# A change to a kernel

A Trainium2 kernel in raw Bass. Each change is traced through the code before it is run; then its result is given, and at the end why.

## The inputs

From the reference program:

~~~python
kernel_name = 'mk_gnn_preln_d4_gnn_r8_3beef2'
~~~

The reference program's inputs, by name, type and shape:

~~~text
x: float32 [6250, 64]
src: int32 [200000]
dst: int32 [200000]
edge_attr_16: float32 [200000, 16]
edge_attr_64: float32 [200000, 64]
L0_gnn_W_l: float32 [64, 64]
L0_gnn_b_l: float32 [64]
L0_gnn_W_r: float32 [64, 64]
L0_gnn_b_r: float32 [64]
L0_gnn_W_e: float32 [16, 64]
L0_gnn_att: float32 [4, 16]
L0_gnn_bias: float32 [64]
L0_gnn_gamma: float32 [64]
L0_gnn_beta: float32 [64]
L1_gnn_W1: float32 [64, 64]
L1_gnn_W2: float32 [64, 64]
L1_gnn_W3: float32 [64, 64]
L1_gnn_W4: float32 [64, 1]
L2_gnn_M_W: float32 [64, 128]
L2_gnn_M_b: float32 [64]
L2_gnn_U_W: float32 [64, 128]
L2_gnn_U_b: float32 [64]
L3_gnn_W: float32 [64, 64]
L3_gnn_b: float32 [64]
~~~

## The kernel

This version passes the check below. Parts that the changes do not touch are left out, as marked.

~~~python
from contextlib import ExitStack
import concourse.bass as bass
from concourse import mybir
F32 = mybir.dt.float32
BF16 = mybir.dt.bfloat16
I32 = mybir.dt.int32
F16 = mybir.dt.float16
ALU = mybir.AluOpType
ACT = mybir.ActivationFunctionType
AX_X = mybir.AxisListType.X
P = 128
D = 64
N = 6250
NT = (N + P - 1) // P
NP = NT * P
E = 200000
HEADS, C = 4, 16
G = 8
NCH = 1568
EP = NCH * P
NG = NCH // G
PAD = NP - 1
WIN = 8
HI = P // WIN
LO = NP // HI
NW = NP // WIN
ITEMS = NCH + NW - 1
IT = (ITEMS + P - 1) // P
CH = 2
CI = 1176
CJ = 6
CB = 7
SLOTS = (6, 6, 6, 4, 6, 6, 4, 4)
CR = 7
NI = CH * CI
BIG = 3.0e38
GB, GQ = 28, 7
NQ = GB // GQ
# ... lines 39 to 41 left out
ZW = 1056
ZB = 14
# ... lines 44 to 46 left out
CP, CQ = 112, NCH // 112
ROUND = 1.5 * 2.0 ** 23
PT7 = 7
PIECE = NT // PT7
# ... lines 51 to 53 left out
    def __init__(self, eng, sem, base=0):
        self.eng, self.sem, self.base, self.n = eng, sem, base, 0
# ... lines 56 to 63 left out
def wait_reuse(eng, sem, value):
    if not (isinstance(value, int) and value == 0):
        eng.wait_ge(sem, value)
class Stage:
# ... lines 68 to 79 left out
    def sb(self, name, shape, dt=F32):
        return self.ctx.enter_context(self.nc.sbuf_tensor(f"{self.name}_{name}", shape, dt))
    def ps(self, name, shape, dt=F32):
        return self.ctx.enter_context(self.nc.psum_tensor(f"{self.name}_{name}", shape, dt))
    def sem(self, name):
        self.sems.append(self.ctx.enter_context(self.nc.semaphore(f"{self.name}_{name}")))
        return self.sems[-1]
# ... lines 87 to 90 left out
def spread(ap, shape):
    return ap.to_broadcast(shape)
def constants(nc, g, top):
    g.ident = top.sb("ident", [P, P])
# ... lines 95 to 147 left out
        step = InOrder(dve, s_dve)
# ... lines 149 to 162 left out
def node_table(nc, g, name, src, w, width, bias_row, outs, norm=True, after=None, beside=None):
    with Stage(nc, name) as st:
# ... lines 165 to 167 left out
        pt = [st.ps(f"pt{k}", [P, 512]) for k in range(2)]
        pw = [st.ps(f"pw{k}", [P, 512]) for k in range(2)]
        s_ln, s_act, s_h = st.sem("ln"), st.sem("act"), st.sem("h")
        s_w, s_one, s_t, s_tc, s_m, s_mc, s_o = (st.sem(k) for k in ("w", "one", "t", "tc", "m", "mc", "o"))
# ... lines 172 to 185 left out
        with st.block() as block:
# ... lines 187 to 202 left out
            def _(pe):
# ... lines 204 to 211 left out
                pe.wait_ge(s_one, 1)
# ... lines 213 to 247 left out
class Degrees:
    J, R, HALF = 28, 2, NCH // 2
    def __init__(self, nc, g, st, part):
        self.nc, self.g, self.part = nc, g, part
        J, R = self.J, self.R
# ... lines 253 to 256 left out
        self.ohl = [st.sb(f"dgohl{k}", [P, J // 2, P, 2], BF16) for k in range(R)]
# ... lines 258 to 260 left out
    def load(self, sp):
# ... lines 262 to 264 left out
        v, g, J, R = self.nc.vector, self.g, self.J, self.R
        step = InOrder(dve, self.s_x)
# ... lines 267 to 290 left out
        J, R = self.J, self.R
# ... lines 292 to 301 left out
def segment_ends(nc, g, top):
# ... lines 303 to 310 left out
    with Stage(nc, "ends") as st:
# ... lines 312 to 320 left out
        rows = st.sb("rows", [P, NT, W2], I32)
# ... lines 322 to 329 left out
        s_d, s_g = st.sem("d"), st.gather_sem(g, "rows")
        s_cl, s_ci, s_oh, s_h, s_hc, s_p = (st.sem(k) for k in ("cl", "ci", "oh", "h", "hc", "p"))
        with st.block() as block:
            @block.vector
            def _(dve):
# ... lines 335 to 339 left out
                for (w, lo_i, lo, hi, ohl, ohh, H, cum, ps, pp), x in zip(hist, (g.last_c, key)):
# ... lines 341 to 344 left out
                    for oh, n, y in ((ohl, P, lo), (ohh, w, hi)):
                        v.tensor_tensor(oh[:, :, :], spread(g.count[0:CP, 0:n].unsqueeze(1), [CP, CQ, n]),
                                        spread(y[:, :].unsqueeze(2), [CP, CQ, n]), ALU.is_equal).then_inc(s_oh, 1)
                for k, (w, lo_i, lo, hi, ohl, ohh, H, cum, ps, pp) in enumerate(hist):
                    dve.wait_ge(s_h, k + 1)
                    v.tensor_copy(H[:, :], ps[:, 0:w]).then_inc(s_hc, 1)
                for k, (w, lo_i, lo, hi, ohl, ohh, H, cum, ps, pp) in enumerate(hist):
# ... lines 352 to 357 left out
                    if k == 0:
                        step(v.tensor_copy(cli[:, :], cl[:, :]))
                        dve.sem_inc(s_cl, 1)
# ... lines 361 to 377 left out
            def _(pool):
                nc.gpsimd.iota(ci[:, :], [[1, CQ]], base=0, channel_multiplier=CQ).then_inc(s_ci, 1)
                nc.gpsimd.iota(icol[:, :], [[P, IT]], base=0, channel_multiplier=1).then_inc(s_ci, 1)
                nc.gpsimd.iota(dump_i[:, :], [[CP, CQ]], base=NP, channel_multiplier=1).then_inc(s_ci, 1)
# ... lines 382 to 422 left out
def expand_rows(nc, g, st, res):
    TB = NCH // 14
# ... lines 425 to 431 left out
    with st.block() as block:
        @block.sync
        def _(sp):
            degrees.load(sp)
            sp.wait_ge(g.s_zero, 16 * (ZR + 2))
            sp.sem_inc(s_ix, 1)
# ... lines 438 to 455 left out
        def _(pool):
            for b in range(14):
                nc.gpsimd.indirect_dma_start(out=tail[:, b, :], out_offset=None, in_=g.tab_r,
                                             in_offset=bass.IndirectOffsetOnAxis(ap=g.next_c[:, 0, b:b + 1], axis=0))\
# ... lines 460 to 462 left out
            for t in range(NT):
                nc.gpsimd.indirect_dma_start(out=g.xe, in_=res[:, t, D:2 * D], in_offset=None,
                                             out_offset=bass.IndirectOffsetOnAxis(ap=sc_row[:, t:t + 1], axis=0))\
# ... lines 466 to 468 left out
def turns(eng, n, turn):
    turn(0)
    with eng.Fori(1, n - 1) as i:
        turn(i)
# ... lines 473 to 478 stand in the diff
    TURNS = NBT // R
    LAST = NBT - 1
    with Stage(nc, "att") as st:
        dst = st.sb("dst", [P, NCH])
        we = st.sb("we", [GQ * 16, GQ * D])
        att = st.sb("att", [P, D])
        c_row2 = st.sb("c_row2", [P, P, 2], F16)
        c_lo2 = st.sb("c_lo2", [P, LO, 2], F16)
        acc = [[st.sb(f"acc{c}_{b}", [P, LO], BF16) for b in range(CR)] for c in range(CH)]
        msg = st.sb("msg", [P, GB, W0])
        with Stage(nc, "attc") as sc:
            dst_i = sc.sb("dst_i", [P, NCH], I32)
            c_lo_i = sc.sb("c_lo_i", [P, LO], I32)
            s_c, s_k, s_one, s_io = (sc.sem(k) for k in ("c", "k", "one", "io"))
            with sc.block() as block:
                @block.sync
                def _(sp):
                    sp.dma_start(dst_i[:, :], g.d["dst_cols"]).then_inc(s_c, 16)
                    sp.dma_start(att[:, :], g.d["L0_att"].partition_broadcast(P)).then_inc(s_c, 16)
                    sp.wait_ge(s_one, 1)
                    for j in range(GQ):
                        sp.dma_start(we[j * 16:(j + 1) * 16, j * D:(j + 1) * D], g.d["L0_W_e"]).then_inc(s_c, 16)
                    sp.wait_ge(s_c, 32 + 16 * GQ)
                    sp.sem_inc(s_k, 1)
                @block.gpsimd
                def _(pool):
                    nc.gpsimd.iota(c_lo_i[:, :], [[1, LO]], base=0, channel_multiplier=0).then_inc(s_io, 1)
                @block.vector
                def _(dve):
                    nc.vector.memset(we[:, :], 0.0).then_inc(s_one, 1)
                    nc.vector.memset(msg[:, :, :], 1.0).then_inc(s_one, 1)
                    for c in range(CH):
                        nc.vector.memset(acc[c][CR - 1][:, :], 0.0).then_inc(s_one, 1)
                    dve.wait_ge(s_io, 1)
                    for k in range(2):
                        nc.vector.tensor_copy(c_lo2[:, :, k], c_lo_i[:, :]).then_inc(s_one, 1)
                        nc.vector.tensor_copy(c_row2[:, :, k], g.count[:, :]).then_inc(s_one, 1)
                    dve.wait_ge(s_k, 1)
                    nc.vector.tensor_copy(dst[:, :], dst_i[:, :]).then_inc(s_one, 1)
        ix = [st.sb(f"ix{s}", [P, GB], I32) for s in range(R)]
        ends = st.sb("ends", [GH, P + 2], I32)
        dall = [st.sb(f"dall{k}", [P, GQ, P], I32) for k in range(NQ)]
        ea = [st.sb(f"ea{k}", [GQ * 16, P]) for k in range(NQ)]
        xe = [st.sb(f"xe{k}", [P, GQ, D]) for k in range(NQ)]
        S = [st.sb(f"S{s}", [P, GB, P]) for s in range(R)]
        gl = [st.sb(f"gl{s}", [P, GB, D]) for s in range(R)]
        t1 = st.sb("t1", [P, GQ, D])
        t2 = st.sb("t2", [P, GQ, D])
        L = [st.sb(f"L{s}", [P, HEADS, GB]) for s in range(R)]
        apart = st.sb("apart", [GH, P + 1])
        fw = st.sb("fw", [GH, P])
        top_ = st.sb("top", [GH, P])
        ex = st.sb("ex", [GH, P])
        xb = st.sb("xb", [P, 2 * GH])
        o = [st.sb(f"o{s}", [P, GB, W0 + HEADS]) for s in range(R)]
        ohv = [[st.sb(f"ohv{c}_{h}", [P, CJ, P, 2], BF16) for h in range(2)] for c in range(CH)]
        ohl = [[st.sb(f"ohl{c}_{h}", [P, CJ // 2, LO, 2], BF16) for h in range(2)] for c in range(CH)]
# ... lines 536 to 549 stand in the diff
        s_ea, s_xe = ([st.sem(f"{k}{q}") for q in range(NQ)] for k in ("ea", "xe"))
        s_gl = [[st.gather_sem(g, f"gl{s}{k}") for k in range(NQ)] for s in range(R)]
        s_oh, s_mm, s_acc = ([st.sem(f"{k}{c}") for c in range(CH)] for k in ("oh", "mm", "acc"))
        s_st = [[st.sem(f"st{c}_{b}") for b in range(CR)] for c in range(CH)]
        def known(n, under):
            return isinstance(n, int) and n < under
        with st.block() as block:
            @block.sync
            def _(sp):
                def turn(i):
                    for m in range(CB * CJ):
                        for c in range(CH):
                            row = sp.value_load(g.flush[0:1, bass.ds(i * (CB * CJ) + (c * CI + m), 1)])
                            sp.wait_ge(s_acc[c], i * (CB * CJ) + (m + 1))
                            sp.dma_start(g.A[bass.ds(row, P), :], acc[c][m % CR][:, :],
                                         bounds_check="skip_entire_dma").then_inc(s_st[c][m % CR], 16)
                turns(sp, TURNS, turn)
                for c in range(CH):
                    for b in range(CR):
                        sp.wait_ge(s_st[c][b], 16 * (CI // CR))
            @block.gpsimd
            def _(pool):
                def turn(i):
                    for s in range(R):
                        pool.wait_ge(s_ix[s], i * 16 + 16)
                        for k in range(NQ):
                            if not known(i, 1):
                                pool.wait_ge(s_msg, i * SL + (s * NQ + k + 1 - SL))
                            pool.sem_inc(s_go, 1)
                            for j in range(GQ):
                                c = k * GQ + j
                                nc.gpsimd.indirect_dma_start(
                                    out=gl[s][:, c, :], out_offset=None, in_=g.tab_l,
                                    in_offset=bass.IndirectOffsetOnAxis(ap=ix[s][:, c:c + 1], axis=0))\
                                    .then_inc(s_gl[s][k], 16)
                turns(pool, TURNS, turn)
            @block.tensor
            def _(pe):
                def item(i, t, c, m):
                    n = i * (CB * CJ) + (at0[t] + m)
# ... lines 590 to 601 stand in the diff
                    n = i * SL + t
                    if not known(n, 2):
                        pe.wait_ge(s_t1, n - 1)
                    pe.wait_ge(s_ea[k], i * (16 * R) + (16 * (t // NQ) + 16))
                    nc.tensor.matmul(pl[k % 2][:, 0:GQ * D], ea[k][:, :], we[:, :], start=True, stop=False,
                                     skip_group_check=True)
                    pe.wait_ge(s_S, n + 1)
                    pe.wait_ge(s_xe[k], i * (16 * R) + (16 * (t // NQ) + 16))
                def expand(t, j):
                    k = t % NQ
                    mm = nc.tensor.matmul(pl[k % 2][:, j * D:(j + 1) * D], S[t // NQ][:, k * GQ + j, :], xe[k][:, j, :],
                                          start=False, stop=j == GQ - 1, skip_group_check=True)
                    if j == GQ - 1:
# ... lines 615 to 620 stand in the diff
                    pe.wait_ge(s_exp, b + 1)
                    nc.tensor.transpose(pt[:, P:P + GH], ex[:, :], g.ident[0:GH, 0:GH])
                    nc.tensor.transpose(pt[:, P + GH:P + 2 * GH], top_[:, :], g.ident[0:GH, 0:GH]).then_inc(s_back, 1)
                def sums(b, s, q, js):
                    n = b * NQ + q
                    if js[0] == 0:
                        wait_reuse(pe, s_ev, n)
                        pe.wait_ge(s_exm, b + 1)
                        pe.wait_ge(s_msg, n + 1)
                    for j in js:
                        mm = nc.tensor.matmul(pm[:, j * W0:(j + 1) * W0], S[s][:, q * GQ + j, :],
                                              msg[:, q * GQ + j, :], start=True, stop=True)
                    if js[-1] == GQ - 1:
                        mm.then_inc(s_sum, 1)
                def turn(i):
                    for t in range(SL):
                        s, k = divmod(t, NQ)
                        b = i * R + s
                        first, second = not known(b, 1), not known(b, 2)
                        place = PLACE[SLOTS[t]]
                        for m in range(CJ):
                            if m in place:
                                for c in range(CH):
                                    item(i, t, c, place.index(m))
                            if m == 0:
                                attributes(i, t)
                            expand(t, m)
# ... lines 648 to 657 left out
                turns(pe, TURNS, turn)
# ... lines 659 to 665 left out
            def _(dve):
                v = nc.vector
                def same(i, t):
                    s, k = divmod(t, NQ)
                    n = i * SL + t
# ... lines 671 to 678 stand in the diff
                    n0 = i * (CB * CJ) + (c * CI + at0[t])
                    if not known(i, 1) or t >= 2:
                        dve.wait_ge(s_mm[c], i * (CB * CJ) + (at0[t - 1] if t >= 2 else (-SLOTS[SL - 1], 0)[t]))
                    v.tensor_tensor(ohv[c][h][:, 0:w, :, :], spread(c_row2[:, :, :].unsqueeze(1), [P, w, P, 2]),
                                    spread(g.vals[:, bass.ds(n0, w), :].unsqueeze(2), [P, w, P, 2]), ALU.is_equal)\
                        .then_inc(s_oh[c], 1)
                    v.tensor_tensor(ohl[c][h][:, 0:w // 2, :, :], spread(c_lo2[:, :, :].unsqueeze(1), [P, w // 2, LO, 2]),
                                    spread(g.lo[:, bass.ds(n0, w)].rearrange("p (j two) -> p j two", two=2).unsqueeze(2),
                                           [P, w // 2, LO, 2]), ALU.is_equal).then_inc(s_oh[c], 1)
                def logits(i, n, b, s, k):
                    step = InOrder(dve, s_step, n * 3 + (b * 4 + 4))
                    dve.wait_ge(s_pl, n + 1)
                    dve.wait_ge(s_gl[s][k], i * (16 * GQ) + 16 * GQ)
                    v.tensor_tensor(t1[:, :, :], pl[k % 2][:, 0:GQ * D].rearrange("p (c d) -> p c d", d=D),
                                    gl[s][:, k * GQ:(k + 1) * GQ, :], ALU.add).then_inc(s_t1, 1)
# ... lines 694 to 700 stand in the diff
                    if k == NQ - 1:
                        dve.sem_inc(s_L, 1)
                def softmax(b, n):
                    step = InOrder(dve, s_step, n * 3 + (b * 4 + 4))
                    dve.wait_ge(s_ends, b * (16 * HEADS) + 16 * HEADS)
                    step(v.tensor_tensor(apart[:, :], ends[:, 0:P + 1], ends[:, 1:P + 2], ALU.subtract))
# ... lines 707 to 709 left out
                    step(v.tensor_tensor_scan(fw[:, :], apart[:, 0:P], LT, -BIG, ALU.add, ALU.max))
                    wait_reuse(dve, s_back, b)
                    step(v.tensor_tensor_scan(top_[:, ::-1], apart[:, 1:P + 1][:, ::-1], fw[:, ::-1], -BIG,
                                              ALU.add, ALU.max))
                    v.tensor_tensor(fw[:, :], LT, top_[:, :], ALU.subtract).then_inc(s_sub, 1)
                def messages(b, s):
                    wait_reuse(dve, s_sum, b * NQ)
                    dve.wait_ge(s_xb, b + 1)
                    for k in range(NQ):
# ... lines 719 to 725 stand in the diff
                        s, k = divmod(t, NQ)
                        b = i * R + s
                        same(i, t)
                        for c in range(CH):
                            items(i, t, c)
                        if k == 1 and known(b, 1):
                            v.memset(apart[:, :], 0.0).then_inc(s_step, 4)
                        elif k == 1:
                            softmax(b - 1, i * SL + (t - 1))
                        if k == 2 and not known(b, 1):
                            messages(b - 1, 1 - s)
                        if t:
# ... lines 738 to 743 stand in the diff
                messages(LAST, LAST % R)
            @block.scalar
            def _(act):
                def load_group(n, k, s, i):
                    c0 = n * GQ
                    if not known(n, NQ):
                        act.wait_ge(s_pl, n + (1 - NQ))
                    act.dma_start(ea[k][:, :], g.d["ea16"][bass.ds(c0 * 16, GQ * 16), :]).then_inc(s_ea[k], 16)
                    act.dma_start(xe[k][:, :, :], g.xe[0:EP, :].rearrange("(p c) d -> p c d", p=P)
                                  [:, bass.ds(c0, GQ), :]).then_inc(s_xe[k], 16)
                def load_dst(n, k):
                    c0 = n * GQ
                    if not known(n, NQ):
                        act.wait_ge(s_S, n + (1 - NQ))
                    act.dma_start(dall[k][:, :, :].rearrange("p g e -> p (g e)"),
                                  g.d["dst"][bass.ds(c0 * P, GQ * P)].partition_broadcast(P)).then_inc(s_dall[k], 16)
                def load_index(b, s, done):
                    for k in range(NQ):
                        wait_reuse(act, s_gl[s][k], done)
                    act.dma_start(ix[s][:, :], g.d["src_cols"][:, bass.ds(b * GB, GB)]).then_inc(s_ix[s], 16)
                def load_ends(b):
                    wait_reuse(act, s_sub, b)
                    for h in range(HEADS):
                        act.dma_start(ends[h * GB:(h + 1) * GB, :], g.d["dst_edges"][bass.ds(b * GB, GB), :])\
                            .then_inc(s_ends, 16)
                def weights(b):
                    act.wait_ge(s_sub, b + 1)
                    wait_reuse(act, s_back, b)
                    nc.scalar.activation(ex[:, :], fw[:, :], ACT.Exp).then_inc(s_exp, 1)
                def by_edge(b, s, i):
                    wait_reuse(act, s_msg, b * NQ)
# ... lines 775 to 778 left out
                    act.wait_ge(s_back, b + 1)
                    nc.scalar.activation(xb[:, :], pt[:, P:P + 2 * GH], ACT.Copy).then_inc(s_xb, 1)
                    act.wait_ge(s_xb, b + 1)
                    nc.scalar.activation(msg[:, :, D:D + HEADS], exb, ACT.Copy).then_inc(s_exm, 1)
                    nc.scalar.activation(o[s][:, :, W0:W0 + HEADS], topb, ACT.Copy).then_inc(s_top, 1)
                def keep_sums(b, s, q):
                    act.wait_ge(s_sum, b * NQ + (q + 1))
                    nc.scalar.activation(o[s][:, q * GQ:(q + 1) * GQ, 0:W0],
                                         pm[:, 0:GQ * W0].rearrange("p (c w) -> p c w", w=W0), ACT.Copy).then_inc(s_ev, 1)
                    if q == NQ - 1:
                        act.wait_ge(s_ev, b * NQ + NQ)
                        act.wait_ge(s_top, b + 1)
                        act.dma_start(g.tot0[:, bass.ds(b * GB, GB), :], o[s][:, :, :]).then_inc(s_out[s], 16)
                def count(i, t, c, m):
# ... lines 793 to 799 stand in the diff
                        load_index(1, 1, 0)
                        load_ends(0)
                        for n in range(3):
                            load_dst(n, n)
                            load_group(n, n, 0, 0)
                    final = isinstance(i, int) and i == TURNS - 1
                    for t in range(SL):
                        s, k = divmod(t, NQ)
                        b = i * R + s
                        first, second = not known(b, 1), not known(b, 2)
                        if not (final and t + 3 >= SL):
                            load_dst(i * SL + (t + 3), (k + 3) % NQ)
                        place = PLACE[SLOTS[t]]
                        for m in range(CJ):
                            if m in place:
                                for c in range(CH):
                                    count(i, t, c, place.index(m))
                            if m == 1 and not (final and t + 3 >= SL):
                                load_group(i * SL + (t + 3), (k + 3) % NQ, s, i)
                            if k == 1 and first and m == 4:
                                weights(b - 1)
                            if k == 1 and first and m == 5:
                                by_edge(b - 1, 1 - s, i + (s - 1))
                            if k == 2 and first and m == 3:
                                load_ends(b)
                            if k == 1 and m == 4 and first and not (final and s == 1):
# ... lines 826 to 830 left out
                turns(act, TURNS, turn)
# ... lines 832 to 837 left out
                for s in range(R):
                    act.wait_ge(s_out[s], 16 * TURNS)
        old = st.sb("old", [P, LO], BF16)
        s_old, s_sm, s_join = (st.sem(k) for k in ("old", "sm", "join"))
        with st.block() as block:
            @block.sync
            def _(sp):
                row = sp.value_load(g.joinw[0:1, 0:1], min_val=0, max_val=(NW - 1) * P)
                sp.dma_start(old[:, :], g.A[bass.ds(row, P), :]).then_inc(s_old, 16)
                sp.wait_ge(s_sm, 1)
                sp.dma_start(g.A[bass.ds(row, P), :], old[:, :]).then_inc(s_join, 16)
# ... lines 849 to 854 left out
def sum_chunks(nc, g, name, wb):
    with Stage(nc, name) as st:
        R, RB = 2, 4
        KB, TB = 4, 4
# ... lines 859 to 861 left out
        dst_i = st.sb("dst_i", [P, NCH], I32)
        dst = st.sb("dst", [P, NCH])
# ... lines 864 to 868 left out
        S = [st.sb(f"S{s}", [P, G, P]) for s in range(RB)]
# ... lines 870 to 877 left out
        pt = [st.ps(f"pt{k}", [P, 512]) for k in range(TB)]
        s_c, s_k, s_one, s_go, s_tp, s_tv = (st.sem(k) for k in ("c", "k", "one", "go", "tp", "tv"))
        s_msg, s_mm, s_ev, s_a, s_st, s_mb, s_t1 = (
            [st.sem(f"{k}{s}") for s in range(R)] for k in ("msg", "mm", "ev", "a", "st", "mb", "t1"))
        s_da, s_S, s_out, s_ea, s_ix = ([st.sem(f"{k}{s}") for s in range(RB)] for k in ("da", "S", "out", "ea", "ix"))
# ... lines 883 to 887 left out
        with st.block() as block:
            @block.sync
            def _(sp):
                sp.dma_start(dst_i[:, :], g.d["dst_cols"]).then_inc(s_c, 16)
                sp.dma_start(wbs[:, :], wb).then_inc(s_c, 16)
                sp.wait_ge(s_c, 32)
                sp.sem_inc(s_k, 1)
            @block.vector
            def _(dve):
                nc.vector.tensor_copy(eye[:, :], g.ident[:, :]).then_inc(s_one, 1)
                dve.wait_ge(s_k, 1)
                nc.vector.tensor_copy(dst[:, :], dst_i[:, :]).then_inc(s_one, 1)
# ... lines 900 to 907 left out
        with st.block() as block:
            @block.sync
            def _(sp):
                def body(u, dt, b, n, h):
                    if h == 0:
                        if not (isinstance(dt, int) and dt < 2):
                            sp.wait_ge(s_tp, dt * NK + (-NK))
                        sp.dma_start(a[b][:, :], Arows[bass.ds(dt * P, P), :]).then_inc(s_a[b], 16)
                    for s in range(R):
# ... lines 917 to 919 left out
                        sp.dma_start(ixs[q][:, :], g.d["src_cols"][:, bass.ds(c0, G)]).then_inc(s_ix[q], 16)
                        wait_reuse(sp, s_S[q], dt)
                        sp.dma_start(dall[q][:, :, :].rearrange("p g e -> p (g e)"),
                                     g.d["dst"][bass.ds(c0 * P, G * P)].partition_broadcast(P)).then_inc(s_da[q], 16)
                        wait_earlier(sp, s_mb[s], u)
                        sp.dma_start(ea[q][:, :], g.d["ea64T"][:, bass.ds(c0 * P, G * P)]).then_inc(s_ea[q], 16)
                steps(sp, body)
            @block.vector
            def _(dve):
                def body(u, dt, b, n, h):
                    for s in range(R):
# ... lines 931 to 934 left out
                        nc.vector.tensor_tensor(
                            S[q][:, :, :], dall[q][:, :, :],
                            spread(dst[:, bass.ds(c0, G)].unsqueeze(2), [P, G, P]), ALU.is_equal)\
                            .then_inc(s_S[q], 1)
# ... lines 939 to 944 left out
            def _(pe):
                def body(u, dt, b, n, h):
# ... lines 947 to 963 left out
                    for s in range(R):
                        wait_reuse(pe, s_ev[s], u)
                        pe.wait_ge(s_S[h * R + s], dt + 1)
                        pe.wait_ge(s_msg[s], u + 1)
# ... lines 968 to 973 left out
            def _(act):
                def body(u, dt, b, n, h):
# ... lines 976 to 987 left out
                    for s in range(R):
                        wait_earlier(act, s_mm[s], u)
                        act.wait_ge(s_t1[s], u + 1)
                        nc.scalar.activation(msg[h * R + s][:, :, :], t1[h * R + s][:, :, :], ACT.Relu)\
                            .then_inc(s_msg[s], 1)
                    for s in range(R):
# ... lines 994 to 997 left out
                        nc.scalar.activation(o[q][:, :, :], pm[s][:, :, :], ACT.Copy).then_inc(s_ev[s], 1)
# ... lines 999 to 1006 left out
            def _(pool):
                def body(u, dt, b, n, h):
                    for s in range(R):
# ... lines 1010 to 1012 left out
                        pool.sem_inc(s_go, 1)
# ... lines 1014 to 1021 left out
def combine_chunks(nc, g, name, W, U):
# ... lines 1023 to 1027 left out
    with Stage(nc, name) as st:
# ... lines 1029 to 1036 left out
        pt = [st.ps(f"pt{k}", [P, 512]) for k in range(2)]
        s_l, s_t, s_tc, s_d, s_o = (st.sem(k) for k in ("l", "t", "tc", "d", "o"))
        s_g, s_sc = st.gather_sem(g, "rows"), st.gather_sem(g, "carries")
        s_m = st.sem("m")
        with st.block() as block:
# ... lines 1042 to 1052 left out
            def _(pe):
                pe.wait_ge(s_l, 16)
                for b in range(B):
                    if b >= 2:
                        pe.wait_ge(s_tc, b - 1)
                    nc.tensor.transpose(pt[b % 2][0:W, 0:BP], lrow[:, b, :], g.ident[0:BP, 0:BP]).then_inc(s_t, 1)
# ... lines 1059 to 1064 left out
            def _(dve):
                for b in range(B):
                    dve.wait_ge(s_t, b + 1)
                    nc.vector.tensor_copy(LT[:, b * BP:(b + 1) * BP], pt[b % 2][0:W, 0:BP]).then_inc(s_tc, 1)
# ... lines 1069 to 1073 left out
                for b in range(B):
                    dve.wait_ge(s_t, B + b + 1)
                    nc.vector.tensor_copy(crow[:, b, :], pt[b % 2][0:BP, 0:W]).then_inc(s_tc, 1)
# ... lines 1077 to 1083 left out
            def _(pool):
                def rows(r):
                    for t in r:
                        nc.gpsimd.indirect_dma_start(
                            out=V[:, t, :], out_offset=None, in_=tot,
                            in_offset=bass.IndirectOffsetOnAxis(ap=g.last_row[:, t:t + 1], axis=0)).then_inc(s_g, 16)
                rows(range(FIRST))
                pool.wait_ge(s_tc, 2 * B)
                for b in range(B):
                    nc.gpsimd.indirect_dma_start(
                        out=carries, in_=crow[:, b, :], in_offset=None,
                        out_offset=bass.IndirectOffsetOnAxis(ap=g.carry_to[:, b:b + 1], axis=0)).then_inc(s_sc, 16)
# ... lines 1096 to 1098 left out
def combine_softmax(nc, g, name, U):
# ... lines 1100 to 1105 left out
    with Stage(nc, name) as st:
# ... lines 1107 to 1121 left out
        pt = [st.ps(f"pt{k}", [P, 512]) for k in range(2)]
        s_l, s_t, s_tc, s_d, s_o, s_z, s_a = (st.sem(k) for k in ("l", "t", "tc", "d", "o", "z", "a"))
        s_g, s_sc = st.gather_sem(g, "rows"), st.gather_sem(g, "carries")
        s_m = st.sem("m")
        with st.block() as block:
# ... lines 1127 to 1191 left out
            def _(pool):
                def rows(r):
# ... lines 1194 to 1232 left out
def attention_update(nc, g, U):
    with Stage(nc, "bn") as st:
        row = [st.sb(k, [P, D]) for k in ("bias", "gamma", "beta")]
# ... lines 1236 to 1241 left out
        ps = st.ps("ps", [P, 512])
        s_c, s_d, s_mm, s_a = (st.sem(k) for k in ("c", "d", "mm", "a"))
# ... lines 1244 to 1298 left out
        self.dr = st.sb("dr", [P, IT, P + 2], I32)
# ... lines 1300 to 1302 left out
        self.s_dr, self.s_sr = st.gather_sem(g, "dr"), st.gather_sem(g, "sr")
# ... lines 1304 to 1322 left out
def item_columns(nc, g, rows):
    dr, sr, cur, near, win, s_b = rows.dr, rows.sr, rows.cur, rows.near, g.win, rows.s_b
    with Stage(nc, "itemc") as st:
# ... lines 1326 to 1328 left out
        pt = [st.ps(f"pt{k}", [P, 4, P]) for k in range(2)]
# ... lines 1330 to 1390 left out
def layer1(nc, g):
    PASSES, GR = 3, NT // PIECE
    CW = PIECE * P
    with Stage(nc, "l1") as st:
# ... lines 1395 to 1407 left out
        with Stage(nc, "l1v") as sn:
# ... lines 1409 to 1413 left out
            s_c, s_d, s_m = sn.sem("c"), sn.sem("d"), sn.sem("m")
# ... lines 1415 to 1442 left out
        s_c, s_d, s_sm, s_t, s_tc, s_nm, s_add, s_go = (st.sem(k) for k in
# ... lines 1444 to 1446 left out
        def known(n, under):
            return isinstance(n, int) and n < under
# ... lines 1449 to 1454 left out
        with st.block() as block:
            @block.sync
            def _(sp):
                sp.dma_start(w2[:, :], g.d["L1_W2T2"][0:D, :]).then_inc(s_c, 16)
                def load(n, col):
# ... lines 1460 to 1468 left out
                sp.wait_ge(s_c, 16)
            @block.tensor
            def _(pe):
                def transposes(n, k):
                    pe.wait_ge(s_sm, n + 1)
                    pe.sem_inc(s_go, 1)
# ... lines 1475 to 1484 left out
                pe.wait_ge(s_c, 16)
# ... lines 1486 to 1539 left out
def node_product(nc, g, name, srcs, w, out, post=None):
    K = D * len(srcs)
    with Stage(nc, name) as st:
        ws = st.sb("ws", [K, D])
        sT = st.sb("sT", [K, NP])
        pt = [st.ps(f"pt{k}", [P, 512]) for k in range(2)]
# ... lines 1546 to 1590 left out
def add_relu(nc, g, name, t, bias):
    with Stage(nc, name) as st:
        row = st.sb("row", [P, D])
        s_c, s_d = st.sem("c"), st.sem("d")
        with st.block() as block:
            @block.sync
            def _(sp):
                sp.dma_start(row[:, :], bias.partition_broadcast(P)).then_inc(s_c, 16)
                sp.wait_ge(s_c, 16)
            @block.vector
            def _(dve):
                step = InOrder(dve, s_d)
                dve.wait_ge(s_c, 16)
# ... lines 1604 to 1625 left out
def hops(nc, g, y):
    R, TURNS = PIECE, NT // PIECE
    HOPS = 2
    with Stage(nc, "l3") as st:
# ... lines 1630 to 1656 left out
        with st.block() as block:
# ... lines 1658 to 1662 left out
            def _(sp):
                for hop in range(HOPS):
# ... lines 1665 to 1671 left out
                    if hop == 0:
                        for s in range(R):
                            sp.wait_ge(s_mm[s], TURNS)
# ... lines 1675 to 1690 left out
            def _(dve):
# ... lines 1692 to 1699 left out
                for hop in range(HOPS):
                    done = hop * TURNS
                    def turn(i):
                        for s in range(R):
                            dve.wait_ge(s_mm[s], i + (done + 1))
                            dve.sem_inc(s_go, 1)
# ... lines 1706 to 1711 left out
                        step(v.tensor_tensor(piece(y, i), piece(y, i), spread(piece(dis, i), small), ALU.mult))
                        if hop + 1 < HOPS:
                            step(v.tensor_tensor(piece(g.h, i), piece(y, i), spread(piece(dis, i), small), ALU.mult))
                            split_piece(v, step, piece(g.h, i), E3[1], i, r)
                    repeat(dve, TURNS, turn)
def scratch(nc, g):
    def dram(name, shape, dt=F32):
        return nc.dram_tensor(name, shape, dt).ap()
    g.tab_l, g.tab_r = dram("tab_l", [NP, D]), dram("tab_r", [NP, D])
    g.xe = dram("xe", [EP + NP, D])
    g.tot0, g.tot64 = dram("tot0", [P, NCH, W0 + HEADS]), dram("tot64", [P, NCH, D])
    g.car0, g.car64 = dram("car0", [NP + NCH, W0 + HEADS]), dram("car64", [NP + NCH, D])
    g.A = dram("A", [NW * P, LO], BF16)
    g.AT = dram("AT", [NP, NP], BF16)
    g.scr_win = dram("scr_win", [IT * P + 2])
def layer0(nc, g):
    with Stage(nc, "l0") as st:
        with Stage(nc, "cnt") as sc:
            g.vals = sc.sb("vals", [P, NI, 2], F16)
            g.lo = sc.sb("lo", [P, NI], F16)
            g.flush = sc.sb("flush", [1, NI], I32)
            g.joinw = sc.sb("joinw", [1, CH - 1], I32)
            g.joink = sc.sb("joink", [P, CH - 1])
            with Stage(nc, "items") as si:
                rows = ItemRows(nc, g, si)
                node_table(nc, g, "tab0", g.h, g.d["L0_Wlr"], 2 * D, g.d["L0_blr"], [g.tab_l, g.tab_r],
                           after=expand_rows, beside=rows)
                item_columns(nc, g, rows)
            edge_loop(nc, g)
        g.U = st.sb("U", [P, NT, W0 + HEADS])
        combine_softmax(nc, g, "comb0", g.U)
        attention_update(nc, g, g.U)
def clear_rows(g, act, part):
    rows = g.xe.rearrange("(p a) d -> p (a d)", p=P).rearrange("p (n r z) -> p n r z", r=ZB, z=ZW)
    if part[0] == 0:
# ... lines 1747 to 1749 left out
        act.dma_start(g.car64[0:NP, :].rearrange("(p t) d -> p (t d)", p=P).rearrange("p (r z) -> p r z", r=7),
                      spread(g.zero[:, 0:NT // 7 * D].unsqueeze(1), [P, 7, NT // 7 * D])).then_inc(g.s_zero, 16)
    for n in part:
        act.dma_start(rows[:, n, :, :], spread(g.zero[:, :].unsqueeze(1), [P, ZB, ZW])).then_inc(g.s_zero, 16)
# ... lines 1754 to 1781 left out
def lay_out(i):
# ... lines 1783 to 1785 left out
    dst = np.full(EP, PAD, np.int32)
# ... lines 1787 to 1801 left out
    rows = np.full((NCH + 1, P + 2), NP + 1, np.int32)
    rows[:NCH, 2:] = dst.reshape(NCH, P)
    rows[0, 0:2] = -1
    rows[1, 0] = -1
# ... lines 1806 to 1845 left out
~~~

## The check

Each version is built for the chip and then run in the instruction-level simulator with its race detector on. The run must end, and the outputs must be finite and agree with the reference within bounds. A version can fail by a data race, a semaphore race, a deadlock, NaN or inf, wrong values, a read of memory that it has not written, or a refusal by the build. The simulator fills memory that was never written with NaN and refuses most reads of bytes that still belong to an earlier tile. The race detector takes semaphore waits and drains, with what follows from them, as order. Queue order serves between TensorE's matmuls and transposes, except in the row-tile case below; on another engine it does not order a compute instruction's write after an earlier compute instruction's read, whatever the distance. It also counts as data races, when nothing orders them, two engines on one PSUM bank and 32-partition quadrant, reads included; two matmuls from different row tiles of one tiling mode into one bank and quadrant; and two Pool instructions in which different Q7 cores both read or both write the same 16 partitions, the cores being counted from each operand's start partition. A wait on an engine's compute instruction covers its earlier compute instructions. Most reads of SBUF or PSUM bytes last written under another tensor's name are refused, padding included.

## Change 1, to the kernel above

~~~diff
--- before.py
+++ after.py
@@ -473,6 +473,7 @@
     turn(n - 1)
 def edge_loop(nc, g):
     R, GH = 2, GB * HEADS
+    PCB = 3
     at0 = [sum(SLOTS[:t]) for t in range(len(SLOTS) + 1)]
     PLACE = {6: range(6), 4: (0, 1, 3, 4)}
     SL = R * NQ
@@ -536,14 +537,17 @@
         pl = [st.ps(f"pl{k}", [P, 512]) for k in range(2)]
         pt = st.ps("pt", [P, 512])
         pm = st.ps("pm", [P, 512])
-        pc = [[st.ps(f"pc{c}_{b}", [P, 512]) for b in range(2)] for c in range(CH)]
+        pc = [st.ps(f"pc{b}", [P, 512]) for b in range(PCB)]
+        pd = st.ps("pd", [P, 512])
         LT = pt[0:GH, 0:P]
         exb = xb[:, 0:GH].rearrange("p (h c) -> p c h", h=HEADS)
+        exbp = pt[:, P:P + GH].rearrange("p (h c) -> p c h", h=HEADS)
+        attp, dstp = pd[:, 0:D], pd[:, D:D + R * GB]
         topb = xb[:, GH:2 * GH].rearrange("p (h c) -> p c h", h=HEADS)
         s_step, s_go = st.sem("step"), st.sem("go")
         s_S, s_pl, s_t1, s_L, s_LT, s_sub, s_exp, s_back, s_xb, s_exm, s_msg, s_sum, s_ev, s_top = (st.sem(k) for k in (
             "S", "pl", "t1", "L", "LT", "sub", "exp", "back", "xb", "exm", "msg", "sum", "ev", "top"))
-        s_ends = st.sem("ends")
+        s_ends, s_pd = st.sem("ends"), st.sem("pd")
         s_out = [st.sem(f"out{s}") for s in range(R)]
         s_ix = [st.sem(f"ix{s}") for s in range(R)]
         s_dall = [st.sem(f"dall{k}") for k in range(NQ)]
@@ -590,12 +594,13 @@
                     h = t % 2
                     if m == 0:
                         pe.wait_ge(s_oh[c], i * (2 * SL) + (2 * t + 2))
-                    if not known(n, 2):
-                        pe.wait_ge(s_acc[c], n + (-1))
-                    nc.tensor.matmul(pc[c][m % 2][:, 0:LO], ohv[c][h][:, m, :, 0], ohl[c][h][:, m // 2, :, m % 2],
+                    bank = pc[(2 * (at0[t] + m) + c) % PCB]
+                    if not known(n, 2 - c):
+                        pe.wait_ge(s_acc[1 - c], n + (-1 if c == 0 else 0))
+                    nc.tensor.matmul(bank[:, 0:LO], ohv[c][h][:, m, :, 0], ohl[c][h][:, m // 2, :, m % 2],
                                      start=True, stop=False)
                     wait_reuse(pe, s_acc[c], n)
-                    nc.tensor.matmul(pc[c][m % 2][:, 0:LO], ohv[c][h][:, m, :, 1], acc[c][(at0[t] + m - 1) % CR][:, :],
+                    nc.tensor.matmul(bank[:, 0:LO], ohv[c][h][:, m, :, 1], acc[c][(at0[t] + m - 1) % CR][:, :],
                                      start=False, stop=True).then_inc(s_mm[c], 1)
                 def attributes(i, t):
                     k = t % NQ
@@ -615,6 +620,7 @@
                         mm.then_inc(s_pl, 1)
                 def scores(b, s):
                     wait_reuse(pe, s_xb, b)
+                    wait_reuse(pe, s_msg, b * NQ)
                     pe.wait_ge(s_L, b + 1)
                     nc.tensor.transpose(LT, L[s][:, :, :].rearrange("p h c -> p (h c)"), g.ident[:, :]).then_inc(s_LT, 1)
                 def back(b):
@@ -671,8 +677,12 @@
                     if not known(n, SL):
                         dve.wait_ge(s_sum, n + (1 - SL))
                     dve.wait_ge(s_dall[k], i * (16 * R) + (16 * s + 16))
+                    if k == 0:
+                        v.tensor_copy(dstp[:, s * GB:(s + 1) * GB], dst[:, bass.ds(i * (R * GB) + t * GQ, GB)])\
+                            .then_inc(s_pd, 1)
+                        dve.wait_ge(s_pd, i * R + (s + 2))
                     v.tensor_tensor(S[s][:, k * GQ:(k + 1) * GQ, :], dall[k][:, :, :],
-                                    spread(dst[:, bass.ds(i * (R * GB) + t * GQ, GQ)].unsqueeze(2), [P, GQ, P]),
+                                    spread(dstp[:, t * GQ:(t + 1) * GQ].unsqueeze(2), [P, GQ, P]),
                                     ALU.is_equal).then_inc(s_S, 1)
                 def items(i, t, c):
                     h, w = t % 2, SLOTS[t]
@@ -694,7 +704,7 @@
                     dve.wait_ge(s_t1, n + 1)
                     step(v.scalar_tensor_tensor(out=t2[:, :, :], in0=t1[:, :, :], scalar=0.2, in1=t1[:, :, :],
                                                 op0=ALU.mult, op1=ALU.max))
-                    step(v.tensor_tensor(t2[:, :, :], t2[:, :, :], spread(att[:, :].unsqueeze(1), [P, GQ, D]),
+                    step(v.tensor_tensor(t2[:, :, :], t2[:, :, :], spread(attp.unsqueeze(1), [P, GQ, D]),
                                          ALU.mult))
                     step(v.tensor_reduce(L[s][:, :, k * GQ:(k + 1) * GQ].rearrange("p h g -> p g h"),
                                          t2[:, :, :].rearrange("p g (h c) -> p g h c", c=C), AX_X, ALU.add))
@@ -719,7 +729,7 @@
                         v.tensor_tensor(
                             msg[:, k * GQ:(k + 1) * GQ, 0:D].rearrange("p g (h c) -> p g h c", c=C),
                             gl[s][:, k * GQ:(k + 1) * GQ, :].rearrange("p g (h c) -> p g h c", c=C),
-                            spread(exb[:, k * GQ:(k + 1) * GQ, :].unsqueeze(3), [P, GQ, HEADS, C]), ALU.mult)\
+                            spread(exbp[:, k * GQ:(k + 1) * GQ, :].unsqueeze(3), [P, GQ, HEADS, C]), ALU.mult)\
                             .then_inc(s_msg, 1)
                 def turn(i):
                     for t in range(SL):
@@ -738,6 +748,7 @@
                             logits(i, i * SL + (t - 1), b if k else b - 1, s if k else 1 - s, (k - 1) % NQ)
                         elif not known(i, 1):
                             logits(i - 1, i * SL + (-1), b - 1, 1, NQ - 1)
+                v.tensor_copy(attp, att[:, :]).then_inc(s_pd, 1)
                 turns(dve, TURNS, turn)
                 logits(TURNS - 1, NBT * NQ - 1, LAST, LAST % R, NQ - 1)
                 softmax(LAST, NBT * NQ)
@@ -793,7 +804,7 @@
                     n, times = at0[t] + m, CB * CJ // CR
                     wait_reuse(act, s_st[c][n % CR], i * (16 * times) + 16 * (n // CR))
                     act.wait_ge(s_mm[c], i * (CB * CJ) + (n + 1))
-                    nc.scalar.activation(acc[c][n % CR][:, :], pc[c][m % 2][:, 0:LO], ACT.Copy).then_inc(s_acc[c], 1)
+                    nc.scalar.activation(acc[c][n % CR][:, :], pc[(2 * n + c) % PCB][:, 0:LO], ACT.Copy).then_inc(s_acc[c], 1)
                 def turn(i):
                     if known(i, 1):
                         load_index(0, 0, 0)
~~~

### Trace

1. The hunks, in the diff's order.
- `PCB = 3`: a new constant.
- `pc` goes from four PSUM banks to a ring of three, and bank `pd` is added. New views: `exbp` on `pt[:, 128:240]`, `attp = pd[:, 0:64]`, `dstp = pd[:, 64:120]`.
- New semaphore `s_pd`.
- `item`: the bank is `(2*(at0[t]+m)+c) % 3`, and the reuse wait moves to `s_acc[1 - c]`.
- `scores`: adds `wait_reuse(pe, s_msg, b * NQ)`.
- `same`: at `k == 0` copies 28 columns of `dst` into `dstp` and waits on `s_pd`; the compare reads `dstp`.
- `logits`: reads `attp` in place of `att`.
- `messages`: reads `exbp` (PSUM) in place of `exb` (SBUF).
- One copy `attp <- att` before the turns.
- `count`: reads `pc[(2*n+c) % 3]`.

2. Space and operands. Banks: `pl` 2, `pt` 1, `pm` 1, `pc` 3, `pd` 1, which is 8 as before. `dst`, `att` and `pd` are fp32, so the VectorE writes to PSUM are 4-byte. Each changed `tensor_tensor` has one PSUM input (`dstp`, `attp` or `exbp`) and one SBUF input, the limit that the Trainium skill, PSUM — Partial Sum Buffer, sets for VectorE. Only VectorE touches `pd`. The operands are legal.

3. The ring of three. With n the item count and q = 2n + c, a turn holds sum(SLOTS) = 42 items per chain, so 84 values of q, and 84 % 3 = 0: the static bank index is right on every trip. PE and ACT both use `at0[t] + m`, so they name the same bank. Is the bank's earlier user, q − 3, copied out before reuse?
- c = 0: q − 3 = 2(n − 2) + 1, chain 1, item n − 2, done at `s_acc[1] >= n - 1`. The code waits for `n + (-1)`, skipped for n < 2. At n = 2, q = 4, bank 1, last used by (c=1, n=0): the wait is for 1.
- c = 1: q − 3 = 2(n − 1), chain 0, item n − 1, done at `s_acc[0] >= n`. The code waits for n, skipped for n = 0. At n = 1, q = 3, bank 0, last used by (c=0, n=0): the wait is for 1.
- n = 42, c = 0: q = 84, bank 0, earlier user (c=1, n=40), wait `s_acc[1] >= 41`. At the last item, n = 1175, c = 1, the wait is `s_acc[0] >= 1175`.
The dropped wait on `s_acc[c] >= n - 1` is replaced in purpose by these; the read of `acc` keeps `wait_reuse(pe, s_acc[c], n)`. Both new waits name copies that PE already needed one item earlier: (c=1, n−1) waited `s_acc[1] >= n - 1`, and (c=0, n) waited `s_acc[0] >= n`. No cycle is added.

4. The `s_pd` count. The `attp` copy gives 1. Batch (i=0, s=0) gives 2 and waits `0 + 2`; (0, 1) gives 3 and waits 3; (1, 0) gives 4 and waits `2 + 2`. All increments come from VectorE, and the first wait also covers the `attp` copy, ahead of the first `logits` at t = 1. For t = 4..7 the read is columns 28..55, which the s = 1 copy wrote from `dst` column `i*56 + 28`. The indices agree with the old read.

5. Rewrite of `dstp`. Is the copy at (i, t=0) ordered after the reads of columns 0..27 in turn i − 1, t = 0..3? Queue order does not give it. `same` first waits `s_sum >= n + (1 - SL)`; with n = 8i that is 8(i−1) + 1, the end of `sums` for batch b − 2, q = 0, on PE. That follows `expand` for later groups in PE's program, each behind `pe.wait_ge(s_S, n + 1)`, since `sums` needs `s_msg` of that batch. More directly, `logits` for n − 2 waited `s_pl >= n - 1`, which follows `s_S >= n - 1` and covers compares up to n − 2; the last reader of the half is n − 5. Closed.

6. Rewrite of `pt`. `messages(b)` now reads `pt[:, 128:240]`, written by `back(b)`. The read after write: `dve.wait_ge(s_xb, b + 1)` follows `act.wait_ge(s_back, b + 1)`. The next PE write to the bank is `scores(b + 1)`, which now waits `s_msg >= (b + 1) * 4`, the end of `messages(b)`. Can that wait close a cycle? On VectorE, `messages(b)` sits at k = 2 of batch b + 1, before the `logits` that raises `s_L` to b + 2 at k = 0 of batch b + 2. `scores(b + 1)` already waits for that `s_L`, so the new wait is met earlier in VectorE's program. `back(b + 1)` waits `s_exp`, downstream of `scores(b + 1)`; the lines placing both calls are left out. Neither a race nor a deadlock shows here.

7. Two engines reading `pt`. The Trainium skill, PSUM — Partial Sum Buffer, states that a ScalarE read and a VectorE read of one bank and quadrant collide, even at disjoint columns. ACT reads `pt` in `by_edge`: `activation(xb[:, :], pt[:, P:P + 2 * GH], ACT.Copy).then_inc(s_xb, 1)`. VectorE's four reads of `exbp` follow `s_xb >= b + 1`, so they start after that copy ends. The two later ACT copies read `exb` and `topb`, views of `xb` in SBUF. The next ACT read, `by_edge(b + 1)`, opens with `wait_reuse(act, s_msg, b * NQ)`, here (b + 1) * 4, so all four multiplies are done. For b = 0: `s_xb` 1, then `s_msg` 1..4, then `by_edge(1)` at 4. Lines 775 to 778 of `by_edge` are left out. The `LT` reads in `softmax` are on VectorE, and `s_sub` orders them before ACT's `weights`, `back` and the copy.

8. Values and first writes. `xb[:, 0:GH]` was a plain copy of `pt[:, P:P + GH]` on all 128 partitions, so `exbp` holds the same numbers under the name `pt`, written by `transpose(pt[:, P:P + GH], ex, ...)`. `attp` and `dstp` are fp32 copies, written before their first read as step 4 counts. `att` and `dst` are filled in stage `attc`, ahead of the old reads as well; the new `attp` copy reads `att` at the start of the block, after the earlier block in which `sp.wait_ge(s_c, 32 + 16 * GQ)` covers the load. Each `pc` group opens with `start=True` in a bank of its own, and no matmul touches `pd`.

9. Neighbours. The `attp` copy and the first `dstp` copy write disjoint columns of `pd` from one engine. The dropped use of `exb` by VectorE removes a reader of `xb` and leaves its waits in place.

10. Weighing. No printed line gives a fault: eight banks, a ring whose waits match q − 3, a consistent `s_pd` count. The riskiest new access is VectorE's read of `exbp` in bank `pt`, shared with PE and ACT. It is closed in front by `dve.wait_ge(s_xb, b + 1)` and behind by `wait_reuse(pe, s_msg, b * NQ)` and `wait_reuse(act, s_msg, b * NQ)`. The version is expected to pass.

Verdict before the run: it passes the check (chance of passing: 80 in 100).

### Result

The version passed the check. It also gave the right result on a Trainium2 chip.

## Why change 1 passed

A near version failed with a data race:

~~~text
PsumBankConflict: PSUM bank conflict (core 0): PE WRITE(att_pt) and the earlier DVE READ(att_pt) both use PSUM bank 2, partitions 0-31, and nothing orders them: the earlier instruction is DVE instruction #287 and engine PE is only synchronized with DVE instructions through #281.
Prior Instruction I-6716 : DVE TensorTensor wait:S[att_dall2]>=16 out=[dt.float32@att_S0_set+1792:[[3584, 128], [1, 896]]] in=[dt.int32@att_dall2_set:[[896, 128], [1, 896]], dt.float32@att_pt_set+366:[[512, 128], [1, 7], [0, 128]]] op=AluOpType.is_equal  update:S[att_S]++1
[cut]
~~~

From that version to this one (the hunks that bear on the fault; 14 others are left out):

~~~diff
--- before.py
+++ after.py
@@ -539,16 +538,15 @@
         pt = st.ps("pt", [P, 512])
         pm = st.ps("pm", [P, 512])
-        pc = [[st.ps(f"pc{c}_{b}", [P, 512]) for b in range(2)] for c in range(CH)]
+        pc = [st.ps(f"pc{b}", [P, 512]) for b in range(PCB)]
+        pd = st.ps("pd", [P, 512])
         LT = pt[0:GH, 0:P]
         exb = xb[:, 0:GH].rearrange("p (h c) -> p c h", h=HEADS)
         exbp = pt[:, P:P + GH].rearrange("p (h c) -> p c h", h=HEADS)
-        DC = P + 2 * GH
-        attp = pl[0][:, GQ * D:(GQ + 1) * D]
+        attp, dstp = pd[:, 0:D], pd[:, D:D + R * GB]
         topb = xb[:, GH:2 * GH].rearrange("p (h c) -> p c h", h=HEADS)
         s_step, s_go = st.sem("step"), st.sem("go")
         s_S, s_pl, s_t1, s_L, s_LT, s_sub, s_exp, s_back, s_xb, s_exm, s_msg, s_sum, s_ev, s_top = (st.sem(k) for k in (
             "S", "pl", "t1", "L", "LT", "sub", "exp", "back", "xb", "exm", "msg", "sum", "ev", "top"))
-        s_ends, s_dc, s_att = st.sem("ends"), st.sem("dc"), st.sem("att")
-        s_dr = [st.sem(f"dr{s}") for s in range(R)]
+        s_ends, s_pd = st.sem("ends"), st.sem("pd")
         s_out = [st.sem(f"out{s}") for s in range(R)]
         s_ix = [st.sem(f"ix{s}") for s in range(R)]
@@ -622,14 +621,8 @@
                 def scores(b, s):
                     wait_reuse(pe, s_xb, b)
+                    wait_reuse(pe, s_msg, b * NQ)
                     pe.wait_ge(s_L, b + 1)
                     nc.tensor.transpose(LT, L[s][:, :, :].rearrange("p h c -> p (h c)"), g.ident[:, :]).then_inc(s_LT, 1)
-                def columns(b, s, load):
-                    if not known(b, 2):
-                        pe.wait_ge(s_S, b * NQ + (-NQ))
-                    pe.wait_ge(s_dr[s], load)
-                    nc.tensor.matmul(pt[:, DC + s * GB:DC + (s + 1) * GB], dr[s][:, :], g.ident[0:GB, 0:GB],
-                                     start=True, stop=True).then_inc(s_dc, 1)
                 def back(b):
-                    wait_reuse(pe, s_msg, b * NQ)
                     pe.wait_ge(s_exp, b + 1)
                     nc.tensor.transpose(pt[:, P:P + GH], ex[:, :], g.ident[0:GH, 0:GH])
@@ -654,6 +645,4 @@
                         first, second = not known(b, 1), not known(b, 2)
                         place = PLACE[SLOTS[t]]
-                        if k == 2 and not (s == 1 and isinstance(i, int) and i == TURNS - 1):
-                            columns(b + 1, 1 - s, i * 16 + 16 * (s + 1))
                         for m in range(CJ):
                             if m in place:
@@ -690,7 +679,9 @@
                     dve.wait_ge(s_dall[k], i * (16 * R) + (16 * s + 16))
                     if k == 0:
-                        dve.wait_ge(s_dc, i * R + (s + 1))
+                        v.tensor_copy(dstp[:, s * GB:(s + 1) * GB], dst[:, bass.ds(i * (R * GB) + t * GQ, GB)])\
+                            .then_inc(s_pd, 1)
+                        dve.wait_ge(s_pd, i * R + (s + 2))
                     v.tensor_tensor(S[s][:, k * GQ:(k + 1) * GQ, :], dall[k][:, :, :],
-                                    spread(pt[:, DC + t * GQ:DC + (t + 1) * GQ].unsqueeze(2), [P, GQ, P]),
+                                    spread(dstp[:, t * GQ:(t + 1) * GQ].unsqueeze(2), [P, GQ, P]),
                                     ALU.is_equal).then_inc(s_S, 1)
                 def items(i, t, c):
~~~

The easiest place to break is the PSUM home of the new VectorE operands. The Trainium skill, PSUM — Partial Sum Buffer, states that two engines collide on one bank and quadrant even at disjoint columns; the message applies that rule.

The near version kept the `dst` columns in `pt`, from `DC = P + 2 * GH` = 352. The message's read, `att_pt_set+366`, is 352 + 2 × 7: the compare of t = 2, turn 0, columns 366..372. The message cuts off the writer. It is likely `columns(b + 1, 1 - s, ...)` at `k == 2`, b = 0, writing columns 380..407 of the same bank. There `if not known(b, 2)` skips the `s_S` wait, and for later batches `b * NQ + (-NQ)` covers only the half being overwritten, not the compares reading the other half.

This version gives up one `pc` bank (`PCB = 3`) for `pd`. With `attp, dstp = pd[:, 0:D], pd[:, D:D + R * GB]`, VectorE alone writes and reads that bank, and `dve.wait_ge(s_pd, i * R + (s + 2))` orders copy before compare. The remaining new read of `pt`, `exbp`, follows `dve.wait_ge(s_xb, b + 1)` and ends before PE's next write through `wait_reuse(pe, s_msg, b * NQ)`.

The trace in hindsight. Step 2 ("Only VectorE touches `pd`") closed the hazard that the near version met, though step 10 ranked `exbp` as the riskiest access; steps 6 and 7 closed that one, and step 3's ring counts (84 % 3 = 0, waits n − 1 and n) recount correctly.

Left-out lines carried two points: step 5's first argument needs the placement of `sums` (its second, n − 5 against n − 2, needs only the left-out call of `expand` with j = 6 that raises `s_pl`, since the printed loop stops at m = 5), and step 6 the placement of `scores` and `back`. Step 8 assumed an ordering between blocks whose code is not printed. The pass settles these for this version.

To carry over. When an operand moves from SBUF into PSUM, list every engine that touches that bank and check that each pair is ordered by bank and quadrant, not by columns; a wait that protects only the overwritten columns is not enough. When a ring of banks shrinks to make room, recount each reuse wait against the bank's new previous user.
